# Two group-normalised self-attention blocks over a batch of images

A Trainium2 kernel in raw Bass, and a series of changes to it. Each change is traced through the code, then its result is given.

Each engine walks one schedule: a `head`, then `images + 1` rounds of gaps, in which tables of pieces name the gap where the tensor, scalar and vector engines each do their share. Block 0 runs one `score` and one `exp` per gap for the image of the round, while block 1 of earlier images runs as tiles of `score1`, `max1`, `exp1`, `turn` and `pv1`. `bank_uses` replays the tensor engine's order and gives every short product a PSUM bank, with the `bank_full` and `bank_free` counts that its users wait for; half 0 of the query and key products, except `("k0", 0, 0)`, shares bank 2 with `acc`. The SP queue loads `xin` and the three slots of `x1`, stacks the split queries and keys, and stores results; the Pool engine forms running sums and `x1`. Order between engines comes only from semaphores.

## The inputs

The reference program's inputs, by name, type and shape:

~~~text
x: float32 [16, 128, 32, 32]
L0_conv_gn_scale: float32 [128]
L0_conv_gn_bias: float32 [128]
L0_conv_Wq: float32 [128, 128]
L0_conv_bq: float32 [128]
L0_conv_Wk: float32 [128, 128]
L0_conv_bk: float32 [128]
L0_conv_Wv: float32 [128, 128]
L0_conv_bv: float32 [128]
L0_conv_Wp: float32 [128, 128]
L0_conv_bp: float32 [128]
L1_conv_gn_w: float32 [128]
L1_conv_gn_b: float32 [128]
L1_conv_qkv_w: float32 [384, 128]
L1_conv_qkv_b: float32 [384]
L1_conv_proj_w: float32 [128, 128]
L1_conv_proj_b: float32 [128]
~~~

## The kernel

This version passes the check below. Parts that the changes do not touch are left out, as marked.

~~~python
from contextlib import ExitStack
import math
import concourse.bass as bass
from concourse import mybir
F32 = mybir.dt.float32
F32R = mybir.dt.float32r
ALU = mybir.AluOpType
ACT = mybir.ActivationFunctionType
AX = mybir.AxisListType
C = 128
N = 1024
HALF = 512
KT = N // C
HEADS = 4
DH = C // HEADS
SPLIT = 3 * DH
STEPS = 2 * KT
NVEC = 12
RING = 4
SCALE = 1.0 / math.sqrt(C)
EPS = (1e-6, 1e-5)
WQ, WK, WV, WP = range(4)
GAMMA, BETA, BQ, BK, BV, BP = range(6)
GAPS = 4 * STEPS
MAXES = 2 * KT * HEADS
FIRST = MAXES // 2
def folded(pieces):
    out = []
    for name, arg, offset, *at in pieces:
        for back in range(4):
            here = [g - GAPS * back if g is not None and g // GAPS == back else None for g in at]
            if any(g is not None for g in here):
                out.append((name, arg, offset - back, *here))
    return out
TILE_GAPS, TILE_FIRST = 8, 41
def tile_pieces(t, first):
    return [("score1", (t, 0), 0, first, None, None),
            ("score1", (t, 1), 0, first + 1, None, None),
# ... lines 39 to 47 left out
VALUES = [("pv", n, 0, 8 * n + 11, None, None) for n in range(STEPS // 2)]
MAX_EARLY = (
# ... lines 50 to 52 left out
MAX_LATE = (
# ... lines 54 to 56 left out
MAX_AT = sorted([(g, 0) for g in MAX_EARLY] + [(g, 1) for g in MAX_LATE])
EARLY_MAX = [("max", n, 1, g, None, g) for n, (g, late) in enumerate(MAX_AT) if not late]
LATE_MAX = [("max", n, 1, g, None, g) for n, (g, late) in enumerate(MAX_AT) if late]
SHIFTS = [
# ... lines 61 to 70 left out
CHAIN = [
# ... lines 72 to 74 left out
    ("sums", 1, 0, GAPS + 7, GAPS + 7, None), ("recip", (1, 0), 0, None, None, GAPS + 10),
    ("recip", (1, 1), 0, None, None, GAPS + 11), ("recip", (1, 2), 0, None, None, GAPS + 15),
    ("recip", (1, 3), 0, None, None, GAPS + 15), ("proj", 1, 0, GAPS + 19, None, GAPS + 19),
    ("stats1", 1, 0, None, None, GAPS + 20), ("mean1", 0, 0, GAPS + 22, None, GAPS + 22),
    ("var1", 0, 0, GAPS + 23, None, GAPS + 24), ("affine1", 0, 0, None, None, GAPS + 27),
    ("norm1", 0, 0, None, GAPS + 31, None), ("q1", 0, 0, GAPS + 36, GAPS + 36, GAPS + 37),
    ("q1", 1, 0, GAPS + 36, GAPS + 36, GAPS + 37), ("k1", 0, 0, GAPS + 38, GAPS + 38, GAPS + 39),
    ("k1", 1, 0, GAPS + 38, GAPS + 38, GAPS + 39), ("v1", 0, 0, GAPS + 40, GAPS + 40, None),
    ("v1", 1, 0, GAPS + 41, GAPS + 41, None),
]
ROUND = folded(EARLY_MAX + BLOCK1 + VALUES + CHAIN + NEXT0 + SHIFTS + LATE_MAX)
ADD_THEN = {
    2: (("scale", 1, -1),), 4: (("form", 0, 0),), 6: (("rstd", 1, -1),), 20: (("rstd", 0, 2), ("scale", 0, 0),),
}
HEAD = [
    ("norm0", 0, 0, None, 0, None), ("stats0", 0, 1, None, None, 0),
    ("q0", 0, 0, 1, 1, 1), ("k0", 0, 0, 2, 2, 2), ("mean0", 0, 1, 3, None, 3), ("k0", 1, 0, 4, 4, 4),
    ("q0", 1, 0, 5, 5, 5), ("var0", 0, 1, 6, None, 6),
] + [("max", n, 0, 10 + n, None, 10 + n) for n in range(FIRST)] + [
    ("v0", 0, 0, 18, 18, None), ("v0", 1, 0, 19, 19, None), ("affine0", 0, 1, None, None, 20),
    ("gather", 0, 0, None, None, 10 + FIRST), ("shift", 0, 0, 11 + FIRST, None, 11 + FIRST)]
HEAD_GAPS = 12 + FIRST
FIRST_MAX = [*range(4), *(g for g in range(10, 24) for _ in range(2))]
ROUND_FIRST = [p for p in ROUND if (p[0] not in ("max", "gather", "shift") or p[2]) and p[:3] != ("pv", 0, 0)] + [
    ("pv", 0, 0, 8, None, None)] + [
    ("max", FIRST + n, 0, g, None, g) for n, g in enumerate(FIRST_MAX)] + [
    ("gather", 1, 0, None, None, 24), ("shift", 1, 0, 25, None, 25)]
END_AT = {(KT - 5 + n, -2): g for n, g in enumerate((1, 9, 18, 27, 36))}
END_AT.update({(0, -1): 46, (1, -1): 55})
def end_tile_pieces(t, offset, first):
    return [("score1", (t, 0), offset, first, None, None), ("score1", (t, 1), offset, first + 1, None, None),
            ("max1", t, offset, None, None, first + 1), ("exp1", t, offset, None, first + 1, None),
            ("rinv", t, offset, None, None, first + 3), ("turn", t, offset, first + 4, first + 4, None),
            ("pv1a", t, offset, first + 7, first + 8, None), ("pv1b", t, offset, first + 8, None, None)]
TILE_PIECES = ("score1", "max1", "exp1", "rinv", "turn", "pv1a", "pv1b")
END_PIECES = [("out", 1, -2, 45, None, 45), ("pv", 0, 0, 8, None, None)] + [
    (name, arg, -1, g, g, g) for name, arg, g in (("q1", 0, 38), ("q1", 1, 38), ("k1", 0, 40), ("k1", 1, 40))] + [
    ("v1", 0, -1, 45, 45, None), ("v1", 1, -1, 45, 45, None)]
ROUND_END = [p for p in ROUND if p[0] not in TILE_PIECES and p[:3] not in [q[:3] for q in END_PIECES]] + [
    p for (t, offset), first in END_AT.items() for p in end_tile_pieces(t, offset, first)] + END_PIECES
DIRECT = 2
LAST_TILE, LAST_FIRST, LAST_SPACE = 2, 3, 4
def last_tile_pieces(t, offset, first):
    return [("score1", (t, 0), offset, first, None, None), ("score1", (t, 1), offset, first, None, None),
            ("max1", t, offset, None, None, first), ("exp1", t, offset, None, first + 1, None),
            ("rinv", t, offset, None, None, first + 2), ("turn", t, offset, first + 5, first + 5, None),
            ("pv1a", t, offset, first + 10, first + 10, None), ("pv1b", t, offset, first + 10, None, None)]
def tile_of(piece):
    return piece[1][0] if piece[0] == "score1" else piece[1]
LAST_TILES = [(t, -2) for t in range(LAST_TILE, KT)] + [(t, -1) for t in range(KT)]
LAST_AT = {tile: LAST_FIRST + LAST_SPACE * n for n, tile in enumerate(LAST_TILES)}
LAST_BLOCK1 = [p for tile in LAST_TILES for p in last_tile_pieces(*tile, LAST_AT[tile])]
LAST_CHAIN = [
    ("save", 1, -1, None, 4, None), ("sums", 1, -1, 4, 4, None), ("recip", (1, 0), -1, None, None, 5),
    ("recip", (1, 1), -1, None, None, 5), ("recip", (1, 2), -1, None, None, 8), ("recip", (1, 3), -1, None, None, 8),
    ("proj", 1, -1, 14, None, 14), ("stats1", 1, -1, None, None, 14),
    ("mean1", 0, -1, 16, None, 15), ("var1", 0, -1, 17, None, 16), ("affine1", 0, -1, None, None, 17),
    ("norm1", 0, -1, None, 18, None),
    ("q1", 0, -1, 22, 22, 22), ("q1", 1, -1, 22, 22, 22), ("k1", 0, -1, 24, 24, 24), ("k1", 1, -1, 24, 24, 24),
    ("v1", 0, -1, 34, 34, None), ("v1", 1, -1, 34, 34, None),
]
ROUND_LAST = [p for p in folded(VALUES) if p[2] == -1] + LAST_CHAIN + LAST_BLOCK1 + [
    ("out", 0, -2, LAST_AT[3, -2] + 11, None, LAST_AT[3, -2] + 11),
    ("out", 1, -2, LAST_AT[KT - 1, -2] + 11, None, LAST_AT[KT - 1, -2] + 11),
    ("out", 0, -1, LAST_AT[3, -1] + 11, None, LAST_AT[3, -1] + 11),
    ("out", 1, -1, LAST_AT[KT - 1, -1] + 11, None, LAST_AT[KT - 1, -1] + 11),
]
LAST_GAPS = LAST_AT[KT - 1, -1] + 12
PE, SC, VE = 3, 4, 5
BANKED = {"max": VE, "q0": VE, "k0": VE, "q1": VE, "k1": VE, "v0": SC, "v1": SC, "mean0": VE, "var0": VE, "mean1": VE,
          "var1": VE, "shift": VE, "sums": SC, "proj": VE, "out": VE}
IN_ACC = ("q0", "k0", "q1", "k1")
def rounds_of(images):
    return [("head", 0, HEAD_GAPS)] + [("round", i, GAPS if i < images else LAST_GAPS) for i in range(images + 1)]
def pieces_of(kind, i, engine, gap, images):
    table = (HEAD if kind == "head" else ROUND_FIRST if i == 0 else ROUND_END if i == images - 1
             else ROUND_LAST if i == images else ROUND)
    return [(p[0], p[1], i + p[2]) for p in table if p[engine] == gap and 0 <= i + p[2] < images]
def all_pieces(engine, images):
    out, before = [], 0
    for kind, i, gaps in rounds_of(images):
        out += [(piece, before + gap) for gap in range(gaps) for piece in pieces_of(kind, i, engine, gap, images)]
        before += gaps
    return out
def in_head(piece):
    return head_maximum(piece) or (piece[2] == 0 and piece[0] in ("q0", "k0", "v0"))
def head_maximum(piece):
    return piece[0] == "max" and piece[2] == 0 and piece[1] < FIRST
BANKS = 5
FIRST_PIECES = [(("mean0", 0, 0), -1), (("var0", 0, 0), -1)]
def bank_uses(images):
    back = {VE: dict(all_pieces(VE, images)), SC: dict(all_pieces(SC, images))}
    uses, counts, last, free = {}, [[0, 0] for _ in range(BANKS)], [None] * BANKS, [(-1, 0)] * BANKS
    for piece, _ in FIRST_PIECES + all_pieces(PE, images):
        if piece[0] in BANKED:
            shared = (0, 1, 3, 4) if in_head(piece) else (0, 1)
            in_acc = piece[0] in IN_ACC and piece[1] == 0 and piece != ("k0", 0, 0)
            b = 2 if in_acc else min(shared, key=lambda n: free[n])
            uses[piece] = (b, sum(counts[b]), counts[b][0], counts[b][1], last[b])
            last[b] = BANKED[piece[0]]
            free[b] = (back[last[b]].get(piece, -1), len(uses))
            counts[b][0 if last[b] == VE else 1] += 1
    return uses
def bass_two_attention_blocks(nc, x, weights, vectors, constants, out):
    images = x.shape[0]
    x_dram = x.rearrange("b c h w -> b c (h w)")
    out_dram = out.rearrange("b c h w -> b c (h w)")
    uses = bank_uses(images)
    TWO_SETS = KT * (images - 2) + LAST_TILE
    def bank_of(piece):
        return uses[piece][0]
    def filled(piece):
        return uses[piece][1] + 1
    def given_back(piece):
        return uses[piece][2 if BANKED[piece[0]] == VE else 3] + 1
    def tile_set(j, t):
        return (t - LAST_TILE) % 2 if KT * j + t >= TWO_SETS else 0
    def tiles_before(j, t):
        T = KT * j + t
        return T if T <= TWO_SETS else T - 1
    def block_of(i, half, kt):
        return i * 2 * (KT - 1) + half * (KT - 1) + kt - 1
    def ring_slot(i, half, kt):
        return block_of(i, half, kt) % RING
    with ExitStack() as ctx:
        def sb(name, shape, dt=F32):
            return ctx.enter_context(nc.sbuf_tensor(name, shape, dt))
        def ps(name, shape, dt=F32):
            return ctx.enter_context(nc.psum_tensor(name, shape, dt))
        def sem(name):
            return ctx.enter_context(nc.semaphore(name))
# ... lines 206 to 241 left out
        DIFF, NEGMEAN, VARIN, VAREPS, RSTD, GAIN, OFFSET = range(7)
        parts_dram = nc.dram_tensor("parts_dram", (4, C, N), F32).ap()
# ... lines 244 to 257 left out
        GN_STEPS = 5
# ... lines 259 to 265 left out
        STACK_DMAS = 3
# ... lines 267 to 272 left out
        ADDS = 2 * (KT - 1)
# ... lines 274 to 285 left out
        PREP_PE, PREP_VE = 4, 9
        def w(b, which):
            return wts[:, 4 * b + which, :]
        def vec(b, which):
            return vecs[:, 6 * b + which:6 * b + which + 1]
        identity = consts[:, 0, :]
        def max_of(n):
            return n // FIRST * 4 + n // 4 % 4, n // 16 % 2, n % 4
        def halves(h):
            return slice(HALF * h, HALF * (h + 1))
        def tile(t):
            return slice(C * t, C * (t + 1))
        def head(h):
            return slice(DH * h, DH * (h + 1))
        def score_bank(i, index):
            return scores[:, (4 * STEPS * i + index) % 3, :]
        def q_half(i, half):
            return (2 * i + half) % 3
        def score1_pair(j, t):
            return scores[:, 0:2, :].rearrange("p b n -> p (b n)") if tile_set(j, t) else scores1[:, :]
        def out1(j, t):
            return scores[:, 2, 0:C] if KT * j + t >= TWO_SETS else scores1[:, 0:C]
        def probs1_of(j, t):
            return probs[:, 0, 0:2, :].rearrange("p h n -> p (h n)") if tile_set(j, t) else probs1[:, :]
        def turned_of(j, t):
            return probs[:, 0, 2:4, :].rearrange("p h n -> p (h n)") if tile_set(j, t) else turned[:, :]
        def hi_count(b, which, half, i):
            order = ((0, 0), (1, 0), (1, 1), (0, 1)) if (b, i) == (0, 0) else ((0, 0), (0, 1), (1, 0), (1, 1))
            return 4 * i + order.index((which, half)) + 1
        def has0(i):
            return 0 <= i < images
        block = ctx.enter_context(nc.Block())
        @block.sync
        def _(sp):
            sp.dma_start(xin[:, :], x_dram[0]).then_inc(xin_loaded, 16)
            sp.dma_start(wts[:, :, :], weights).then_inc(const_loaded, 16)
            sp.dma_start(x1[:, 1, :], x_dram[1]).then_inc(x1_loaded, 16)
            def load_x(i):
                sp.wait_ge(norm_done[0], i)
                sp.dma_start(xin[:, :], x_dram[i]).then_inc(xin_loaded, 16)
            def put_parts(i):
                for n, which in enumerate(("q0", "k0")):
                    sp.wait_ge(hi_done[0], max(hi_count(0, n, half, i) for half in range(2)))
                    sp.dma_start(parts_dram[2 * n], part[2 * n][:, :].bitcast(F32)).then_inc(parts_out[n], 16)
                    for piece in [(which, h, i) for h in range(2)]:
                        sp.wait_ge(bank_free[bank_of(piece)][VE], given_back(piece))
                    sp.dma_start(parts_dram[2 * n + 1], part[2 * n + 1][:, :].bitcast(F32)).then_inc(parts_out[n], 16)
            def stack_queries(i, half):
                sp.wait_ge(parts_out[0], 32 * (i + 1))
                if 2 * i + half >= 3:
                    sp.wait_ge(score_full, 4 * KT * (2 * i + half - 2) + (half == 0))
                for group, k in enumerate((0, 1, 0)):
                    sp.dma_start(qs[DH * group:DH * (group + 1), q_half(i, half), :, :].bitcast(F32),
                                 parts_dram[k][:, halves(half)].rearrange("(h r) n -> r h n", h=HEADS)).then_inc(
                                     stacked_q[half], 16)
            def stack_keys(i, half):
                sp.wait_ge(parts_out[1], 32 * (i + 1))
                for group, k in enumerate((2, 2, 3)):
                    sp.dma_start(ks[DH * group:DH * (group + 1), i % 2, :, halves(half)].bitcast(F32),
                                 parts_dram[k][:, halves(half)].rearrange("(h r) n -> r h n", h=HEADS)).then_inc(
                                     stacked_k[half], 16)
            def load_shift(i, half):
                piece = ("shift", half, i)
                sp.wait_ge(bank_free[bank_of(piece)][VE], given_back(piece))
                sp.dma_start(qs[SPLIT:SPLIT + 1, q_half(i, half), :, :].rearrange(
                    "p h (t n) -> p (h t) n", n=C).bitcast(F32), neg[:, :].bitcast(F32)).then_inc(shift_loaded, 16)
            def store(i, half):
                piece = ("out", half, i)
                sp.wait_ge(bank_free[bank_of(piece)][VE], given_back(piece))
                sp.dma_start(out_dram[i][:, halves(half)], x1[:, i % 3, halves(half)]).then_inc(stored, 16)
            load_x(1)
            put_parts(0)
            stack_queries(0, 0)
            stack_keys(0, 0)
            stack_keys(0, 1)
            stack_queries(0, 1)
            load_shift(0, 0)
            for i in (0, 2):
                sp.dma_start(x1[:, i, :], x_dram[i]).then_inc(x1_loaded, 16)
            for i in range(images):
                if has0(i + 2):
                    load_x(i + 2)
                if has0(i + 1):
                    put_parts(i + 1)
                    stack_queries(i + 1, 0)
                    stack_keys(i + 1, 0)
                    stack_keys(i + 1, 1)
                if i >= 2:
                    store(i - 2, 0)
                load_shift(i, 1)
                if has0(i + 1):
                    stack_queries(i + 1, 1)
                if i >= 2:
                    store(i - 2, 1)
                if i >= 2 and has0(i + 1):
                    sp.wait_ge(stored, 32 * (i - 1))
                    sp.dma_start(x1[:, (i + 1) % 3, :], x_dram[i + 1]).then_inc(x1_loaded, 16)
                if has0(i + 1):
                    load_shift(i + 1, 0)
            for i in range(images - 2, images):
                for half in range(2):
                    store(i, half)
            sp.wait_ge(stored, 32 * images)
        @block.gpsimd
        def _(pool):
            pool.memset(ones[:, :], 1.0).then_inc(prep_pool, 1)
            pool.wait_ge(prep_pool, 1)
            pool.memset(minus_half[:, :], -0.5).then_inc(prep_pool, 1)
            pool.wait_ge(prep_pool, 2)
            def rstd(b, i):
                piece = (f"var{b}", 0, i)
                pool.wait_ge(bank_free[bank_of(piece)][VE], given_back(piece))
                pool.tensor_tensor(gn[b][:, RSTD:RSTD + 1], gn[b][:, VAREPS:VAREPS + 1], minus_half[:, :],
                                   ALU.pow).then_inc(rstd_done[b], 1)
            def form_x1(i):
                pool.wait_ge(x1_loaded, 16 * max(i + 1, 3))
                pool.tensor_scalar(x1[:, i % 3, :], x1[:, i % 3, :], math.sqrt(0.5), proj_bias[:, 0:1], ALU.mult,
                                   ALU.add).then_inc(x1_formed, 1)
            def scale(half, i):
                pool.wait_ge(recip_done, 4 * (2 * i + half + 1))
                pool.wait_ge(saved, 2 * i + half + 1)
                pool.tensor_tensor(mix[:, halves(half)], mix[:, halves(half)], rb[:, halves(half)],
                                   ALU.mult).then_inc(scaled, 1)
            def add(i, half, kt, two):
                pool.wait_ge(exp_done, 4 * (STEPS * i + KT * half + kt) + 2 * two + 2)
                total = sum0[:, half, 2 * two:2 * two + 2, :]
                if kt == 1:
                    pool.wait_ge(pv_done, STEPS * i + KT * half + 1)
                else:
                    pool.wait_ge(added[two], block_of(i, half, kt))
                pool.tensor_tensor(total, total, probs[:, ring_slot(i, half, kt), 2 * two:2 * two + 2, :],
                                   ALU.add).then_inc(added[two], 1)
            rstd(0, 0)
            pool.wait_ge(rstd_done[0], 1)
            pool.memset(ks[SPLIT:C, :, :, :].bitcast(F32), 1.0).then_inc(prep_pool, 1)
            pool.wait_ge(prep_pool, 3)
            rstd(0, 1)
            pool.wait_ge(prep_ve, PREP_VE)
            for i in range(images):
                for n in range(2 * ADDS - (2 * DIRECT if i == images - 1 else 0)):
# ... lines 426 to 438 left out
        def _(act):
# ... lines 440 to 455 left out
            def save(i, half):
                act.wait_ge(pv_done, STEPS * i + KT * (half + 1))
                if i:
                    piece = ("proj", half, i - 1)
                    act.wait_ge(bank_full[bank_of(piece)], filled(piece))
                act.copy(mix[:, halves(half)], acc[:, :]).then_inc(saved, 1)
            def exp1(j, t):
                act.wait_ge(negmax_done, KT * j + t + 1)
                if KT * j + t:
                    act.wait_ge(turned_full, tiles_before(j, t))
                act.activation(probs1_of(j, t), score1_pair(j, t), ACT.Exp, bias=negmax[:, t:t + 1],
                               accum_out=rowsum[:, t:t + 1]).then_inc(exp1_done, 1)
            def evict(j, t):
                act.wait_ge(turned_full, KT * j + t + 1)
                if KT * j + t:
                    act.wait_ge(pv1_done, tiles_before(j, t))
                act.copy(turned_of(j, t), score1_pair(j, t)).then_inc(evicted, 1)
            def oevict(j, t):
                act.wait_ge(pv1_done, KT * j + t + 1)
                act.wait_ge(rinv_done, KT * j + t + 1)
                if j:
                    before = ("out", t // 4, j - 1)
                    act.wait_ge(bank_full[bank_of(before)], filled(before))
                act.activation(mixed1[:, t, :], out1(j, t), ACT.Identity,
                               scale=rowinv[:, t:t + 1]).then_inc(oevicted, 1)
            def norm(b, i):
                act.wait_ge(affine_done[b], i + 1)
                if b == 0 and i == 1:
                    act.wait_ge(xin_loaded, 16 * (i + 1))
                before = ("v1", 1, i - 3) if b == 0 else ("v0", 1, min(i + 2, images - 1))
                if before[2] >= 0:
                    act.wait_ge(bank_full[bank_of(before)], filled(before))
                elif i:
                    before = ("v0", 1, i - 1)
                    act.wait_ge(bank_full[bank_of(before)], filled(before))
                src = xin[:, :] if b == 0 else x1[:, i % 3, :]
                act.activation(xh[:, :], src, ACT.Identity, bias=gn[b][:, OFFSET:OFFSET + 1],
                               scale=gn[b][:, GAIN:GAIN + 1]).then_inc(norm_done[b], 1)
            def high(b, which, half, i):
                piece = ("qk"[which] + str(b), half, i)
                p = bank_of(piece)
                act.wait_ge(bank_full[p], filled(piece))
                if (which, half) == (0, 0) and i and b == 0:
                    if i == 1:
                        act.wait_ge(rowmax_done, 1)
                    for stacked in (*stacked_q, *stacked_k):
                        act.wait_ge(stacked, 16 * STACK_DMAS * i)
                elif (which, half) == (0, 0) and i:
                    act.wait_ge(score1_full, 2 * KT * i)
                bias = bq_scaled[:, b:b + 1] if which == 0 else vec(b, BK)
                act.activation((part, part1)[b][2 * which][:, halves(half)], banks[p][:, :], ACT.Identity,
                               bias=bias).then_inc(hi_done[b], 1)
            def value(b, half, i):
                piece = (f"v{b}", half, i)
# ... lines 510 to 518 left out
            def row_sums(i, half):
                piece = ("sums", half, i)
                p = bank_of(piece)
                act.wait_ge(bank_full[p], filled(piece))
                if i:
                    act.wait_ge(scaled, 2 * i + half - 1)
                act.copy(rb[:, halves(half)], banks[p][:, :]).then_inc(bank_free[p][SC], 1)
# ... lines 526 to 530 left out
            for kind, i, gaps in rounds_of(images):
                for gap in range(gaps):
                    if kind == "round" and has0(i):
                        exp(i, gap)
                    for name, arg, img in pieces_of(kind, i, SC, gap, images):
# ... lines 536 to 541 left out
                        elif name == "save":
                            save(img, arg)
                        elif name in ("norm0", "norm1"):
                            norm(int(name[-1]), img)
                        elif name in ("q0", "q1", "k0", "k1"):
                            high(int(name[-1]), "qk".index(name[0]), arg, img)
                        elif name in ("v0", "v1"):
                            value(int(name[-1]), arg, img)
                        elif name == "sums":
                            row_sums(img, arg)
        @block.vector
        def _(dve):
            def col(b, n):
                return gn[b][:, n:n + 1]
            def half_stats(b, half, i):
                if b == 1:
                    piece = ("proj", half, i)
                    dve.wait_ge(bank_free[bank_of(piece)][VE], given_back(piece))
                elif half == 0:
                    dve.wait_ge(x1_loaded if i == 1 else xin_loaded, 16 if i == 1 else 16 * (i + 1))
                src = x1[:, i % 3, :] if b or i == 1 else xin[:, :]
                dve.bn_stats(stats[b][:, half, :], src[:, halves(half)]).then_inc(gn_step[b], 1)
                if half:
                    dve.wait_ge(gn_step[b], GN_STEPS * i + 2)
                    dve.bn_aggr(mv[b][:, :], stats[b][:, :, :]).then_inc(gn_step[b], 1)
            def group_mean(b, i):
                piece = (f"mean{b}", 0, i)
                p = bank_of(piece)
                dve.wait_ge(bank_full[p], filled(piece))
                dve.tensor_tensor(col(b, DIFF), mv[b][:, 0:1], banks[p][:, 0:1], ALU.subtract)
# ... lines 572 to 576 left out
            def group_var(b, i):
                piece = (f"var{b}", 0, i)
                p = bank_of(piece)
                dve.wait_ge(bank_full[p], filled(piece))
                dve.tensor_scalar(col(b, VAREPS), banks[p][:, 0:1], EPS[b], None,
                                  ALU.add).then_inc(bank_free[p][VE], 1)
            def affine(b, i):
                dve.wait_ge(rstd_done[b], i + 1)
                dve.tensor_scalar(col(b, GAIN), col(b, RSTD), vec(b, GAMMA), None, ALU.mult).then_inc(gn_step[b], 1)
                dve.wait_ge(gn_step[b], GN_STEPS * (i + 1))
                dve.tensor_scalar(col(b, OFFSET), col(b, NEGMEAN), col(b, GAIN), vec(b, BETA), ALU.mult,
                                  ALU.add).then_inc(affine_done[b], 1)
            def low(b, which, half, i):
                piece = ("qk"[which] + str(b), half, i)
                p = bank_of(piece)
                hi, lo = (part, part1)[b][2 * which:2 * which + 2]
                dve.wait_ge(hi_done[b], hi_count(b, which, half, i))
                bias = bq_scaled[:, b:b + 1] if which == 0 else vec(b, BK)
                dve.scalar_tensor_tensor(out=lo[:, halves(half)], in0=banks[p][:, :], scalar=bias,
                                         in1=hi[:, halves(half)].bitcast(F32), op0=ALU.add,
                                         op1=ALU.subtract).then_inc(bank_free[p][VE], 1)
            def maximum(n, i):
                piece = ("max", n, i)
                p = bank_of(piece)
                t, half, h = max_of(n)
                dve.wait_ge(bank_full[p], filled(piece))
                dve.tensor_reduce(halfmax[:, h, t, half:half + 1], banks[p][:, :], AX.X,
                                  ALU.max).then_inc(bank_free[p][VE], 1)
            def gather(half, i):
                for n in range(2):
                    piece = ("max", FIRST * (half + 1) - 1 - n, i)
                    dve.wait_ge(bank_free[bank_of(piece)][VE], given_back(piece))
                tiles = slice(KT // 2 * half, KT // 2 * (half + 1))
                dve.tensor_reduce(rowmax[:, half, :].rearrange("p (h t) -> p h t", h=HEADS),
                                  halfmax[:, :, tiles, :], AX.X, ALU.max).then_inc(rowmax_done, 1)
            def shift(half, i):
                piece = ("shift", half, i)
# ... lines 614 to 619 left out
            def recip(half, quarter, i):
                if quarter == 0:
                    piece = ("sums", half, i)
                    dve.wait_ge(bank_free[bank_of(piece)][SC], given_back(piece))
                cut = rb[:, HALF * half + C * quarter:HALF * half + C * (quarter + 1)]
                dve.reciprocal(cut, cut).then_inc(recip_done, 1)
# ... lines 626 to 632 left out
            def max1(j, t):
                dve.wait_ge(score1_full, 2 * (KT * j + t + 1))
                dve.tensor_reduce(negmax[:, t:t + 1], score1_pair(j, t), AX.X, ALU.max,
                                  negate=True).then_inc(negmax_done, 1)
            def rinv(j, t):
                dve.wait_ge(exp1_done, KT * j + t + 1)
                dve.reciprocal(rowinv[:, t:t + 1], rowsum[:, t:t + 1]).then_inc(rinv_done, 1)
# ... lines 640 to 696 left out
        def _(pe):
            def score(i, index):
                n, h = divmod(index, 4)
                half, kt = divmod(n, KT)
                if i == 0 and index == 0:
                    pe.wait_ge(prep_pool, 3)
                if kt == 0 and h == 0:
                    pe.wait_ge(shift_loaded, 16 * (2 * i + half + 1))
                    pe.wait_ge(stacked_q[half], 16 * STACK_DMAS * (i + 1))
                    for keys in range(2):
                        pe.wait_ge(stacked_k[keys], 16 * STACK_DMAS * (i + 1))
                if 4 * STEPS * i + index >= 3:
                    pe.wait_ge(exp_done, 4 * STEPS * i + index - 2)
                pe.matmul(score_bank(i, index), ks[0:SPLIT + 1, i % 2, h, tile(kt)],
                          qs[0:SPLIT + 1, q_half(i, half), h, :], start=True, stop=True).then_inc(score_full, 1)
            def pv(i, n):
                half, kt = divmod(n, KT)
                if n == 0:
                    piece = ("v0", 1, i)
                    pe.wait_ge(bank_free[bank_of(piece)][SC], given_back(piece))
                if kt == 0:
                    if 2 * i + half:
                        pe.wait_ge(saved, 2 * i + half)
                    piece = ("k0", 0, i + 1) if half == 0 else ("k1", 0, i - 1)
                    if has0(piece[2]):
                        pe.wait_ge(bank_free[2][VE], given_back(piece))
                pe.wait_ge(exp_done, 4 * (STEPS * i + n + 1))
                for h in range(HEADS):
                    src = sum0[:, half, h, :] if kt == 0 else probs[:, ring_slot(i, half, kt), h, :]
                    mm = pe.matmul(acc[head(h), :], v0[:, i % 2, kt, head(h)], src, start=kt == 0, stop=kt == KT - 1,
                                   tile_position=(0, DH * h))
                mm.then_inc(pv_done, 1)
            def score1(j, t, half):
                if t == 0 and half == 0:
                    for piece in [(which, h, j) for which in ("q1", "k1") for h in range(2)]:
                        pe.wait_ge(bank_free[bank_of(piece)][VE], given_back(piece))
                    if j == 0:
                        for n in range(FIRST):
                            pe.wait_ge(bank_free[bank_of(("max", n, 0))][VE], given_back(("max", n, 0)))
                T = KT * j + t
                if half == 0 and T == TWO_SETS + 1:
                    pe.wait_ge(exp_done, 4 * STEPS * images)
                elif half == 0 and T:
                    pe.wait_ge(oevicted if T <= TWO_SETS else evicted, tiles_before(j, t))
                q_hi, q_lo, k_hi, k_lo = part1
                dst = score1_pair(j, t)[:, halves(half)]
                pe.matmul(dst, q_hi[:, tile(t)], k_hi[:, halves(half)], start=True, stop=False)
                pe.matmul(dst, q_hi[:, tile(t)], k_lo[:, halves(half)], start=False, stop=False)
                pe.matmul(dst, q_lo[:, tile(t)], k_hi[:, halves(half)], start=False,
                          stop=True).then_inc(score1_full, 1)
            def turn(j, t):
                pe.wait_ge(exp1_done, KT * j + t + 1)
                for kt in range(KT):
                    mm = pe.transpose(score1_pair(j, t)[:, tile(kt)], probs1_of(j, t)[:, tile(kt)], identity)
                mm.then_inc(turned_full, 1)
            def pv1(j, t, part_of):
                if part_of == 0:
                    if t == 0:
                        before = ("v1", 1, j)
                        pe.wait_ge(bank_free[bank_of(before)][SC], given_back(before))
                    pe.wait_ge(evicted, KT * j + t + 1)
                    if KT * j + t > TWO_SETS:
                        pe.wait_ge(oevicted, KT * j + t)
                for kt in range(4 * part_of, 4 * part_of + 4):
                    mm = pe.matmul(out1(j, t), turned_of(j, t)[:, tile(kt)], v1[:, kt, :], start=kt == 0,
                                   stop=kt == KT - 1)
                if part_of == 1:
                    mm.then_inc(pv1_done, 1)
            def work(piece):
                name, arg, i = piece
                p, n, by_ve, by_sc, last = uses[piece]
                if n:
                    pe.wait_ge(bank_free[p][last], by_ve if last == VE else by_sc)
                if p == 2 and (name == "q1" or i):
                    pe.wait_ge(saved, 2 * (i - 1) if name[-1] == "0" else min(2 * i + 3, 2 * images))
                dst = banks[p]
                b = int(name[-1]) if name[-1] in "01" else 0
                if name == "max":
                    t, half, h = max_of(arg)
                    if head_maximum(piece):
                        if arg in (0, FIRST // 2):
                            for part_of in (("q0", 0, 0), ("k0", half, 0)):
                                pe.wait_ge(bank_free[bank_of(part_of)][VE], given_back(part_of))
                        for n, (q, k) in enumerate(((0, 2), (0, 3), (1, 2))):
                            mm = pe.matmul(dst[:, :], part[q][head(h), tile(t)], part[k][head(h), halves(half)],
                                           start=n == 0, stop=n == 2, tile_position=(DH * h, 0))
                        mm.then_inc(bank_full[p], 1)
                        return
                    if arg % FIRST == 0:
                        pe.wait_ge(stacked_q[arg // FIRST], 16 * STACK_DMAS * (i + 1))
                    if arg in (0, FIRST // 2) or (arg, i) == (FIRST, 0):
                        pe.wait_ge(stacked_k[half], 16 * STACK_DMAS * (i + 1))
                    mm = pe.matmul(dst[:, :], qs[0:SPLIT, q_half(i, arg // FIRST), h, tile(t % 4)],
                                   ks[0:SPLIT, i % 2, h, halves(half)], start=True, stop=True)
                elif name[0] in "qk":
                    pe.wait_ge(norm_done[b], i + 1)
                    weight = wq_scaled[:, b, :] if name[0] == "q" else w(b, WK)
                    mm = pe.matmul(dst[:, :], weight, xh[:, halves(arg)], start=True, stop=True)
                elif name in ("v0", "v1"):
                    weight = w(0, WV) if b == 0 else wv_proj[:, :]
                    for t in range(4):
                        mm = pe.matmul(dst[:, tile(t)], xh[:, tile(4 * arg + t)], weight, start=True, stop=True)
                elif name in ("mean0", "mean1"):
                    pe.wait_ge(gn_step[b], GN_STEPS * i + 3)
                    mm = pe.matmul(dst[:, 0:1], consts[:, 1 + b, :], mv[b][:, 0:1], start=True, stop=True)
                elif name in ("var0", "var1"):
                    pe.wait_ge(gn_step[b], GN_STEPS * i + 4)
                    mm = pe.matmul(dst[:, 0:1], consts[:, 1 + b, :], gn[b][:, VARIN:VARIN + 1], start=True, stop=True)
                elif name == "shift":
                    pe.wait_ge(rowmax_done, 2 * i + arg + 1)
                    mm = pe.transpose(dst[0:HEADS * KT // 2, 0:C], rowmax[:, arg, :], identity)
                elif name == "sums":
                    direct = range(KT - DIRECT, KT) if (i, arg) == (images - 1, 1) else ()
                    for two in range(2):
                        pe.wait_ge(added[two], (KT - 1) * (2 * i + arg + 1) - len(direct))
                    for kt in (0, *direct):
                        for h in range(HEADS):
                            src = probs[:, ring_slot(i, arg, kt), h, :] if kt else sum0[:, arg, h, :]
                            mm = pe.matmul(dst[head(h), :], ones[:, :], src, start=kt == 0,
                                           stop=kt == (direct[-1] if direct else 0), tile_position=(0, DH * h))
                elif name == "proj":
                    pe.wait_ge(scaled, 2 * i + arg + 1)
                    mm = pe.matmul(dst[:, :], wp_scaled[:, :], mix[:, halves(arg)], start=True, stop=True)
                elif name == "out":
                    pe.wait_ge(oevicted, KT * i + 4 * (arg + 1))
                    for t in range(4):
                        mm = pe.transpose(dst[:, tile(t)], mixed1[:, 4 * arg + t, :], identity)
                mm.then_inc(bank_full[p], 1)
            pe.wait_ge(const_loaded, 48)
# ... lines 826 to 830 left out
            pe.wait_ge(prep_ve, 6)
            pe.matmul(scores1[:, HALF:HALF + C], wv_turned[:, :], w(1, WP), start=True, stop=True).then_inc(prep_pe, 1)
            pe.wait_ge(prep_ve, PREP_VE)
            for kind, i, gaps in rounds_of(images):
                for gap in range(gaps):
                    if kind == "round" and has0(i):
                        score(i, gap)
                    for piece in pieces_of(kind, i, PE, gap, images):
                        name, arg, img = piece
                        if name == "pv":
                            pv(img, 2 * arg)
                            pv(img, 2 * arg + 1)
                        elif name == "score1":
                            score1(img, *arg)
                        elif name in ("pv1a", "pv1b"):
                            pv1(img, arg, "ab".index(name[-1]))
                        elif name == "turn":
                            turn(img, arg)
                        else:
                            work(piece)
def kernel(**inputs):
    import numpy as np
    import concourse.bacc as bacc
    from concourse.bass_utils import run_bass_kernel_spmd as run
    a = {k: np.ascontiguousarray(v) for k, v in inputs.items()}
    wq1, wk1, wv1 = a["L1_conv_qkv_w"].reshape(3, C, C)
    weights = np.ascontiguousarray(np.stack(
        [a["L0_conv_Wq"], a["L0_conv_Wk"], a["L0_conv_Wv"], a["L0_conv_Wp"],
         wq1.T, wk1.T, wv1.T, a["L1_conv_proj_w"].T], axis=1))
    bq1, bk1, bv1 = a["L1_conv_qkv_b"].reshape(3, C)
    vectors = np.ascontiguousarray(np.stack(
        [a["L0_conv_gn_scale"], a["L0_conv_gn_bias"], a["L0_conv_bq"], a["L0_conv_bk"], a["L0_conv_bv"],
         a["L0_conv_bp"], a["L1_conv_gn_w"], a["L1_conv_gn_b"], bq1, bk1, bv1, a["L1_conv_proj_b"]], axis=1))
    channel = np.arange(C)
    constants = np.stack(
        [np.eye(C)] + [(channel[:, None] // g == channel[None, :] // g) / g for g in (C // 32, C // 8)],
        axis=1).astype(np.float32)
    arrays = {"x_dram": a["x"], "weights_dram": weights, "vectors_dram": vectors,
              "constants_dram": np.ascontiguousarray(constants)}
    nc = bacc.Bacc("TRN2", target_bir_lowering=False, num_devices=1)
    args = [nc.dram_tensor(n, v.shape, mybir.dt.from_np(v.dtype), kind="ExternalInput").ap() for n, v in arrays.items()]
    out = nc.dram_tensor("out_0_dram", a["x"].shape, F32, kind="ExternalOutput").ap()
    bass_two_attention_blocks(nc, *args, out)
    return run(nc, [arrays], core_ids=[0]).results[0]["out_0_dram"]
~~~

## The check

Each version is built for the chip and then run in the instruction-level simulator with its race detector on. The run must end, and the outputs must be finite and agree with the reference within bounds. A version can fail by a data race (a PSUM bank conflict among them), a semaphore race, a deadlock, NaN or inf, wrong values, a read of memory that it has not written, or a refusal by the build. The simulator fills memory that was never written with NaN and refuses most reads of bytes that still belong to an earlier tile.

## Change 1, to the kernel above

~~~diff
--- before.py
+++ after.py
@@ -147,8 +147,7 @@
 def rounds_of(images):
     return [("head", 0, HEAD_GAPS)] + [("round", i, GAPS if i < images else LAST_GAPS) for i in range(images + 1)]
 def pieces_of(kind, i, engine, gap, images):
-    table = (HEAD if kind == "head" else ROUND_FIRST if i == 0 else ROUND_END if i == images - 1
-             else ROUND_LAST if i == images else ROUND)
+    table = HEAD if kind == "head" else ROUND_FIRST if i == 0 else ROUND_LAST if i == images else ROUND
     return [(p[0], p[1], i + p[2]) for p in table if p[engine] == gap and 0 <= i + p[2] < images]
 def all_pieces(engine, images):
     out, before = [], 0
~~~

The change drops `ROUND_END` from `pieces_of`, so the round of the last image follows the ordinary `ROUND` table. Two things are to be checked: whether `ROUND` followed by `ROUND_LAST` issues every block-1 tile piece of image `images - 2` exactly once, and whether the order of `score1` calls still matches the `score1_full` counts and the buffers selected through `TWO_SETS`.

`ROUND_END` begins image `images - 3` at tile `KT - 5`, which is 3, so the `ROUND` before it issues tiles 0, 1 and 2 at offset -1. Used for round `images - 1`, `ROUND` therefore issues tiles 0, 1 and 2 of image `images - 2`. `LAST_TILES` then starts that image at `LAST_TILE`, 2. Tile 2 is issued twice.

Tile 2 has T = `KT * (images - 2) + 2`, exactly `TWO_SETS`, so `out1` returns `scores[:, 2, 0:C]`, a bank that `score_bank` gives to every third score. Its `pv1` waits for `evicted`, and `KT * j + t > TWO_SETS` is false. The wait for all of `exp_done` stands in `score1` at `TWO_SETS + 1`: gap 7 of `ROUND_LAST`, ahead of tile 2's `pv1a` at gap 13 there.

Now tile 2 starts at gap 57 of the round still issuing scores. `score` waits only for exps three back, and `evicted` covers the scalar engine only through that eviction. An `exp` released by a newer score reads bank 2 with nothing ordering it against `pv1`'s writes, a collision under the Trainium skill (PSUM — Partial Sum Buffer). The repeated tile comes a round later, so this is met first.

Verdict: it fails with a data race.

Result: the version failed with a data race.

~~~text
PsumBankConflict: PSUM bank conflict (core 0): Activation READ(scores) and the earlier PE WRITE(scores) both use PSUM bank 2, partitions 0-31, and nothing orders them: the earlier instruction is PE instruction #6388 and engine Activation is only synchronized with PE instructions through #6386. Two engines may not access one 2048-byte PSUM bank within the same 32-partition quadrant at the same time, reads included and whether or not their bytes overlap (here partitions 0-127 on PE and 0-127 on Activation): the bank is one single-ported RAM per partition and the hardware does not arbitrate. On trn2 the NEFF runs to completion and NRT reports TRAINIUM_NC_ERROR_TYPE_PSUM_COLLISION (NRT_EXEC_COMPLETED_WITH_ERR, code 1004), a colliding read can return corrupted data and a colliding Activation or DVE write is mostly dropped; measured for every pairing of a PE write, an Activation read or write and a DVE read or write in one block, clean across quadrants and across banks. Order the two with a semaphore wait, or put them on different banks. (neuron-cc's scheduler fences such pairs, in a pass concourse does not run; Tile serializes the accesses to each PSUM bank.)
[cut]
~~~

## Change 2, to the kernel above

~~~diff
--- before.py
+++ after.py
@@ -156,8 +156,6 @@
         out += [(piece, before + gap) for gap in range(gaps) for piece in pieces_of(kind, i, engine, gap, images)]
         before += gaps
     return out
-def in_head(piece):
-    return head_maximum(piece) or (piece[2] == 0 and piece[0] in ("q0", "k0", "v0"))
 def head_maximum(piece):
     return piece[0] == "max" and piece[2] == 0 and piece[1] < FIRST
 BANKS = 5
@@ -167,9 +165,8 @@
     uses, counts, last, free = {}, [[0, 0] for _ in range(BANKS)], [None] * BANKS, [(-1, 0)] * BANKS
     for piece, _ in FIRST_PIECES + all_pieces(PE, images):
         if piece[0] in BANKED:
-            shared = (0, 1, 3, 4) if in_head(piece) else (0, 1)
-            in_acc = piece[0] in IN_ACC and piece[1] == 0 and piece != ("k0", 0, 0)
-            b = 2 if in_acc else min(shared, key=lambda n: free[n])
+            shared = (0, 1, 3, 4) if head_maximum(piece) else (0, 1)
+            b = 2 if piece[0] in IN_ACC and piece[1] == 0 else min(shared, key=lambda n: free[n])
             uses[piece] = (b, sum(counts[b]), counts[b][0], counts[b][1], last[b])
             last[b] = BANKED[piece[0]]
             free[b] = (back[last[b]].get(piece, -1), len(uses))
~~~

The change removes `in_head`, so image 0's `q0`, `k0` and `v0` use banks 0 and 1, except half 0 of `q0` and `k0`, which both use bank 2. Two things are to be checked: whether `k0` half 0 overwrites bank 2 only after `low` has read `q0` from it, and whether the `bank_free` waits on banks 0 and 1 form no cycle in the head.

`("q0", 0, 0)` takes bank 2 at gap 1 as its first user in `bank_uses`, and `("k0", 0, 0)` takes it at gap 2 with one vector-engine use before it. `work` therefore waits for `bank_free[2][VE]` at 1, which `low` of q half 0 raises when it completes. That `low` has waited for `hi_done[0]` at 1, so `high` has read the bank too. `high` of k half 0 then waits for `bank_full` at 2, and `low` for `hi_done[0]` at 2. Both readers of q finish before k is written.

On banks 0 and 1, image 0's `mean0` and `var0` come first. `mean0` of image 1 takes bank 0 at gap 3, `("k0", 1, 0)` bank 1 at gap 4, `("q0", 1, 0)` bank 0 at gap 5 and `var0` of image 1 bank 1 at gap 6. Their waits are for image 0's mean, image 0's variance, `group_mean` at vector gap 3 and `low` at vector gap 4.

`v0` at gaps 18 and 19 takes banks 0 and 1, awaiting maxima freed at vector gaps 16 and 17. Every tensor-engine wait points to an earlier gap, and scalar and vector pieces need products of their own gap or earlier. No cycle forms.

Verdict: it passes the check.

Result: the version passed the check.

## Change 3, to the kernel above

~~~diff
--- before.py
+++ after.py
@@ -96,24 +96,23 @@
 HEAD_GAPS = 12 + FIRST
 FIRST_MAX = [*range(4), *(g for g in range(10, 24) for _ in range(2))]
 ROUND_FIRST = [p for p in ROUND if (p[0] not in ("max", "gather", "shift") or p[2]) and p[:3] != ("pv", 0, 0)] + [
-    ("pv", 0, 0, 8, None, None)] + [
+    ("pv_a", 0, 0, 5, None, None), ("pv_b", 0, 0, 11, None, None)] + [
     ("max", FIRST + n, 0, g, None, g) for n, g in enumerate(FIRST_MAX)] + [
     ("gather", 1, 0, None, None, 24), ("shift", 1, 0, 25, None, 25)]
-END_AT = {(KT - 5 + n, -2): g for n, g in enumerate((1, 9, 18, 27, 36))}
-END_AT.update({(0, -1): 46, (1, -1): 55})
 def end_tile_pieces(t, offset, first):
     return [("score1", (t, 0), offset, first, None, None), ("score1", (t, 1), offset, first + 1, None, None),
             ("max1", t, offset, None, None, first + 1), ("exp1", t, offset, None, first + 1, None),
             ("rinv", t, offset, None, None, first + 3), ("turn", t, offset, first + 4, first + 4, None),
-            ("pv1a", t, offset, first + 7, first + 8, None), ("pv1b", t, offset, first + 8, None, None)]
+            ("pv1a", t, offset, first + 6, first + 7, None), ("pv1b", t, offset, first + 7, None, None)]
+END_AT = {(n % KT, n // KT - 2): TILE_FIRST + TILE_GAPS * n - GAPS for n in range(3, 3 + KT)}
 TILE_PIECES = ("score1", "max1", "exp1", "rinv", "turn", "pv1a", "pv1b")
-END_PIECES = [("out", 1, -2, 45, None, 45), ("pv", 0, 0, 8, None, None)] + [
-    (name, arg, -1, g, g, g) for name, arg, g in (("q1", 0, 38), ("q1", 1, 38), ("k1", 0, 40), ("k1", 1, 40))] + [
-    ("v1", 0, -1, 45, 45, None), ("v1", 1, -1, 45, 45, None)]
-ROUND_END = [p for p in ROUND if p[0] not in TILE_PIECES and p[:3] not in [q[:3] for q in END_PIECES]] + [
+END_PIECES = [("out", 0, -2, 16, None, 16), ("pv_a", 0, 0, 5, None, None), ("pv_b", 0, 0, 11, None, None),
+              ("affine1", 0, -1, None, None, 30), ("norm1", 0, -1, None, 33, None)]
+ROUND_END = [p for p in ROUND if p[0] not in TILE_PIECES and p[:3] != ("pv", 0, 0)
+             and p[:3] not in [q[:3] for q in END_PIECES]] + [
     p for (t, offset), first in END_AT.items() for p in end_tile_pieces(t, offset, first)] + END_PIECES
 DIRECT = 2
-LAST_TILE, LAST_FIRST, LAST_SPACE = 2, 3, 4
+LAST_TILE, LAST_FIRST, LAST_SPACE = 3, 3, 4
 def last_tile_pieces(t, offset, first):
     return [("score1", (t, 0), offset, first, None, None), ("score1", (t, 1), offset, first, None, None),
             ("max1", t, offset, None, None, first), ("exp1", t, offset, None, first + 1, None),
@@ -161,6 +160,7 @@
 def head_maximum(piece):
     return piece[0] == "max" and piece[2] == 0 and piece[1] < FIRST
 BANKS = 5
+NOT_IN_ACC = (("k0", 0, 0), ("q0", 0, 1), ("k0", 0, 1))
 FIRST_PIECES = [(("mean0", 0, 0), -1), (("var0", 0, 0), -1)]
 def bank_uses(images):
     back = {VE: dict(all_pieces(VE, images)), SC: dict(all_pieces(SC, images))}
@@ -168,7 +168,7 @@
     for piece, _ in FIRST_PIECES + all_pieces(PE, images):
         if piece[0] in BANKED:
             shared = (0, 1, 3, 4) if in_head(piece) else (0, 1)
-            in_acc = piece[0] in IN_ACC and piece[1] == 0 and piece != ("k0", 0, 0)
+            in_acc = piece[0] in IN_ACC and piece[1] == 0 and piece not in NOT_IN_ACC
             b = 2 if in_acc else min(shared, key=lambda n: free[n])
             uses[piece] = (b, sum(counts[b]), counts[b][0], counts[b][1], last[b])
             last[b] = BANKED[piece[0]]
@@ -718,7 +718,7 @@
                     if 2 * i + half:
                         pe.wait_ge(saved, 2 * i + half)
                     piece = ("k0", 0, i + 1) if half == 0 else ("k1", 0, i - 1)
-                    if has0(piece[2]):
+                    if has0(piece[2]) and piece not in NOT_IN_ACC:
                         pe.wait_ge(bank_free[2][VE], given_back(piece))
                 pe.wait_ge(exp_done, 4 * (STEPS * i + n + 1))
                 for h in range(HEADS):
@@ -837,8 +837,9 @@
                         score(i, gap)
                     for piece in pieces_of(kind, i, PE, gap, images):
                         name, arg, img = piece
-                        if name == "pv":
+                        if name in ("pv", "pv_a"):
                             pv(img, 2 * arg)
+                        if name in ("pv", "pv_b"):
                             pv(img, 2 * arg + 1)
                         elif name == "score1":
                             score1(img, *arg)
@@ -846,7 +847,7 @@
                             pv1(img, arg, "ab".index(name[-1]))
                         elif name == "turn":
                             turn(img, arg)
-                        else:
+                        elif name in BANKED:
                             work(piece)
 def kernel(**inputs):
     import numpy as np
~~~

The change splits the first `pv` piece in two, respaces the block-1 tiles of `ROUND_END`, raises `LAST_TILE` to 3 and moves image 1's half-0 `q0` and `k0` out of bank 2. Two things are to be checked: whether every piece of the tiles in `END_AT` falls in a gap that is issued, and whether `pv` may write `acc` without the wait that `NOT_IN_ACC` skips.

`END_AT` runs n from 3 to 10 with first gap `41 + 8 * n - 64`. For n = 10 that is tile 2 at offset -1, first gap 57. `end_tile_pieces` then puts `pv1a` at tensor gap 63 and scalar gap 64, and `pv1b` at tensor gap 64. A round issues `range(gaps)` with `GAPS` = 64, so gaps 0 to 63, and these entries do not pass through `folded`. That tile's `pv1b` and the scalar half of its `pv1a` are never issued.

`acc` is bank 2, whose one earlier user in `bank_uses` is `("q0", 0, 0)`. The first head maximum waits for that piece's `bank_free`, so `pv` of image 0 may skip the wait for `("k0", 0, 1)`, which now lives in bank 0 or 1.

The lost tile has T = `KT * (images - 2) + 2`. With `LAST_TILE` 3, `TWO_SETS` is T + 1, and the next `score1`, tile 3 in `ROUND_LAST`, waits for `oevicted` at T + 1. Tiles 0 to T - 1 supply T increments. Any further `oevict` waits for `pv1_done` of at least T + 1, which only another `pv1b` raises, and the next one stands behind this `score1` on the tensor queue. `max1` of tile 3 waits for `score1_full` likewise. Nothing moves again.

Verdict: it deadlocks.

Result: the version deadlocked.

~~~text
DeadlockException: Deadlock detected!
simulate(): machine quiescent with 27 timeline(s) still parked — deadlock:
  core 0 I-10784: parked on SemWait { wait: SyncWait { sync_type: semaphore, id: 148, ant_name: Some("score1_full"), wait_mode: sem_ge_imm, wait_value: Some(232), wait_reg: None }, receive_overhead_ns: 7 }
  core 0 I-10786: parked on DeviceAcquire { device: Engine { engine: DVE, component: WAIT_STAGE }, role: OTHER, parts: DeviceParts { mask: 65535, mode: 0 } }
  core 0 I-10787: parked on DeviceAcquire { device: Engine { engine: DVE, component: WAIT_STAGE }, role: OTHER, parts: DeviceParts { mask: 65535, mode: 0 } }
  core 0 I-10789: parked on DeviceAcquire { device: Engine { engine: DVE, component: WAIT_STAGE }, role: OTHER, parts: DeviceParts { mask: 65535, mode: 0 } }
[cut]
~~~

## Change 4, to the kernel above

~~~diff
--- before.py
+++ after.py
@@ -96,24 +96,23 @@
 HEAD_GAPS = 12 + FIRST
 FIRST_MAX = [*range(4), *(g for g in range(10, 24) for _ in range(2))]
 ROUND_FIRST = [p for p in ROUND if (p[0] not in ("max", "gather", "shift") or p[2]) and p[:3] != ("pv", 0, 0)] + [
-    ("pv", 0, 0, 8, None, None)] + [
+    ("pv_a", 0, 0, 5, None, None), ("pv_b", 0, 0, 11, None, None)] + [
     ("max", FIRST + n, 0, g, None, g) for n, g in enumerate(FIRST_MAX)] + [
     ("gather", 1, 0, None, None, 24), ("shift", 1, 0, 25, None, 25)]
-END_AT = {(KT - 5 + n, -2): g for n, g in enumerate((1, 9, 18, 27, 36))}
-END_AT.update({(0, -1): 46, (1, -1): 55})
 def end_tile_pieces(t, offset, first):
     return [("score1", (t, 0), offset, first, None, None), ("score1", (t, 1), offset, first + 1, None, None),
             ("max1", t, offset, None, None, first + 1), ("exp1", t, offset, None, first + 1, None),
             ("rinv", t, offset, None, None, first + 3), ("turn", t, offset, first + 4, first + 4, None),
-            ("pv1a", t, offset, first + 7, first + 8, None), ("pv1b", t, offset, first + 8, None, None)]
+            ("pv1a", t, offset, first + 6, first + 7, None), ("pv1b", t, offset, first + 7, None, None)]
+END_AT = {(n % KT, n // KT - 2): TILE_FIRST + TILE_GAPS * n - GAPS for n in range(3, 3 + KT)}
 TILE_PIECES = ("score1", "max1", "exp1", "rinv", "turn", "pv1a", "pv1b")
-END_PIECES = [("out", 1, -2, 45, None, 45), ("pv", 0, 0, 8, None, None)] + [
-    (name, arg, -1, g, g, g) for name, arg, g in (("q1", 0, 38), ("q1", 1, 38), ("k1", 0, 40), ("k1", 1, 40))] + [
-    ("v1", 0, -1, 45, 45, None), ("v1", 1, -1, 45, 45, None)]
-ROUND_END = [p for p in ROUND if p[0] not in TILE_PIECES and p[:3] not in [q[:3] for q in END_PIECES]] + [
-    p for (t, offset), first in END_AT.items() for p in end_tile_pieces(t, offset, first)] + END_PIECES
+END_PIECES = [("out", 0, -2, 16, None, 16), ("pv_a", 0, 0, 5, None, None), ("pv_b", 0, 0, 11, None, None),
+              ("affine1", 0, -1, None, None, 30), ("norm1", 0, -1, None, 33, None)]
+ROUND_END = [p for p in ROUND if p[0] not in TILE_PIECES and p[:3] != ("pv", 0, 0)
+             and p[:3] not in [q[:3] for q in END_PIECES]] + END_PIECES
+END_TILES = folded([p for (t, offset), first in END_AT.items() for p in end_tile_pieces(t, offset, first)])
 DIRECT = 2
-LAST_TILE, LAST_FIRST, LAST_SPACE = 2, 3, 4
+LAST_TILE, LAST_FIRST, LAST_SPACE = 3, 3, 4
 def last_tile_pieces(t, offset, first):
     return [("score1", (t, 0), offset, first, None, None), ("score1", (t, 1), offset, first, None, None),
             ("max1", t, offset, None, None, first), ("exp1", t, offset, None, first + 1, None),
@@ -122,7 +121,7 @@
 def tile_of(piece):
     return piece[1][0] if piece[0] == "score1" else piece[1]
 LAST_TILES = [(t, -2) for t in range(LAST_TILE, KT)] + [(t, -1) for t in range(KT)]
-LAST_AT = {tile: LAST_FIRST + LAST_SPACE * n for n, tile in enumerate(LAST_TILES)}
+LAST_AT = {tile: LAST_FIRST + LAST_SPACE * n + 3 * (tile[1] == -1) for n, tile in enumerate(LAST_TILES)}
 LAST_BLOCK1 = [p for tile in LAST_TILES for p in last_tile_pieces(*tile, LAST_AT[tile])]
 LAST_CHAIN = [
     ("save", 1, -1, None, 4, None), ("sums", 1, -1, 4, 4, None), ("recip", (1, 0), -1, None, None, 5),
@@ -130,10 +129,12 @@
     ("proj", 1, -1, 14, None, 14), ("stats1", 1, -1, None, None, 14),
     ("mean1", 0, -1, 16, None, 15), ("var1", 0, -1, 17, None, 16), ("affine1", 0, -1, None, None, 17),
     ("norm1", 0, -1, None, 18, None),
-    ("q1", 0, -1, 22, 22, 22), ("q1", 1, -1, 22, 22, 22), ("k1", 0, -1, 24, 24, 24), ("k1", 1, -1, 24, 24, 24),
+    ("q1", 0, -1, 20, 20, 20), ("q1", 1, -1, 20, 20, 20), ("k1", 0, -1, 22, 22, 22), ("k1", 1, -1, 22, 22, 22),
     ("v1", 0, -1, 34, 34, None), ("v1", 1, -1, 34, 34, None),
 ]
-ROUND_LAST = [p for p in folded(VALUES) if p[2] == -1] + LAST_CHAIN + LAST_BLOCK1 + [
+LATER = [p for p in END_TILES if p[2] == -2 and tile_of(p) < LAST_TILE]
+ROUND_END += [p for p in END_TILES if p not in LATER]
+ROUND_LAST = LATER + [p for p in folded(VALUES) if p[2] == -1] + LAST_CHAIN + LAST_BLOCK1 + [
     ("out", 0, -2, LAST_AT[3, -2] + 11, None, LAST_AT[3, -2] + 11),
     ("out", 1, -2, LAST_AT[KT - 1, -2] + 11, None, LAST_AT[KT - 1, -2] + 11),
     ("out", 0, -1, LAST_AT[3, -1] + 11, None, LAST_AT[3, -1] + 11),
@@ -161,6 +162,7 @@
 def head_maximum(piece):
     return piece[0] == "max" and piece[2] == 0 and piece[1] < FIRST
 BANKS = 5
+NOT_IN_ACC = (("k0", 0, 0), ("q0", 0, 1), ("k0", 0, 1))
 FIRST_PIECES = [(("mean0", 0, 0), -1), (("var0", 0, 0), -1)]
 def bank_uses(images):
     back = {VE: dict(all_pieces(VE, images)), SC: dict(all_pieces(SC, images))}
@@ -168,7 +170,7 @@
     for piece, _ in FIRST_PIECES + all_pieces(PE, images):
         if piece[0] in BANKED:
             shared = (0, 1, 3, 4) if in_head(piece) else (0, 1)
-            in_acc = piece[0] in IN_ACC and piece[1] == 0 and piece != ("k0", 0, 0)
+            in_acc = piece[0] in IN_ACC and piece[1] == 0 and piece not in NOT_IN_ACC
             b = 2 if in_acc else min(shared, key=lambda n: free[n])
             uses[piece] = (b, sum(counts[b]), counts[b][0], counts[b][1], last[b])
             last[b] = BANKED[piece[0]]
@@ -718,7 +720,7 @@
                     if 2 * i + half:
                         pe.wait_ge(saved, 2 * i + half)
                     piece = ("k0", 0, i + 1) if half == 0 else ("k1", 0, i - 1)
-                    if has0(piece[2]):
+                    if has0(piece[2]) and piece not in NOT_IN_ACC:
                         pe.wait_ge(bank_free[2][VE], given_back(piece))
                 pe.wait_ge(exp_done, 4 * (STEPS * i + n + 1))
                 for h in range(HEADS):
@@ -837,8 +839,9 @@
                         score(i, gap)
                     for piece in pieces_of(kind, i, PE, gap, images):
                         name, arg, img = piece
-                        if name == "pv":
+                        if name in ("pv", "pv_a"):
                             pv(img, 2 * arg)
+                        if name in ("pv", "pv_b"):
                             pv(img, 2 * arg + 1)
                         elif name == "score1":
                             score1(img, *arg)
@@ -846,7 +849,7 @@
                             pv1(img, arg, "ab".index(name[-1]))
                         elif name == "turn":
                             turn(img, arg)
-                        else:
+                        elif name in BANKED:
                             work(piece)
 def kernel(**inputs):
     import numpy as np
~~~

The change splits the first `pv` piece, respaces the end tiles with `folded`, carries leftovers in `LATER`, and takes image 1's half-0 `q0` and `k0` off bank 2. Two things are to be checked: whether `ROUND_END` and `ROUND_LAST` together issue each tile piece once and in the order the semaphores count, and whether `acc` is free when `pv` skips its wait for `NOT_IN_ACC`.

`END_AT` gives first gaps 1, 9, 17, 25 and 33 to tiles 3 to 7 at offset -2, and 41, 49 and 57 to tiles 0 to 2 at offset -1. Only tile 2 passes gap 63: `folded` leaves `pv1a` at tensor gap 63 and moves its scalar half and `pv1b` to gap 0, offset -2. `LATER` selects exactly those two, as every other offset -2 piece has tile 3 or more. `ROUND_LAST` issues them at gap 0 for the same image `images - 2`, then starts at tile 3, gap 3. Each piece runs once, and `pv1_done` and `oevicted` reach `TWO_SETS`, the count that tile 3's `score1` awaits.

In `bank_uses`, bank 2 has one user before `pv` of image 0: `("q0", 0, 0)`. The first head maximum on the tensor queue waits for its `bank_free`, so both readers are done before `acc` is written.

Image 1's half-0 `q0` and `k0` now take bank 0 or 1. The next users of bank 2 are image 2's `q0` and `k0`, which wait for `saved` at 2, and image 0's `q1`, which waits for 3. Both halves of image 0 have left `acc` by then, so the skipped wait guards nothing. In `ROUND_LAST` the last image's `q1` and `k1` move to gaps 20 and 22, behind tile 7's `score1` at gap 19 and ahead of the next tile's at gap 26.

Verdict: it passes the check.

Result: the version passed the check.

## Change 5, on top of change 4

~~~diff
--- before.py
+++ after.py
@@ -103,7 +103,7 @@
     return [("score1", (t, 0), offset, first, None, None), ("score1", (t, 1), offset, first + 1, None, None),
             ("max1", t, offset, None, None, first + 1), ("exp1", t, offset, None, first + 1, None),
             ("rinv", t, offset, None, None, first + 3), ("turn", t, offset, first + 4, first + 4, None),
-            ("pv1a", t, offset, first + 6, first + 7, None), ("pv1b", t, offset, first + 7, None, None)]
+            ("pv1a", t, offset, first + 7, first + 7, None), ("pv1b", t, offset, first + 7, None, None)]
 END_AT = {(n % KT, n // KT - 2): TILE_FIRST + TILE_GAPS * n - GAPS for n in range(3, 3 + KT)}
 TILE_PIECES = ("score1", "max1", "exp1", "rinv", "turn", "pv1a", "pv1b")
 END_PIECES = [("out", 0, -2, 16, None, 16), ("pv_a", 0, 0, 5, None, None), ("pv_b", 0, 0, 11, None, None),
@@ -482,8 +482,6 @@
                                scale=rowinv[:, t:t + 1]).then_inc(oevicted, 1)
             def norm(b, i):
                 act.wait_ge(affine_done[b], i + 1)
-                if b == 0 and i == 1:
-                    act.wait_ge(xin_loaded, 16 * (i + 1))
                 before = ("v1", 1, i - 3) if b == 0 else ("v0", 1, min(i + 2, images - 1))
                 if before[2] >= 0:
                     act.wait_ge(bank_full[bank_of(before)], filled(before))
@@ -560,8 +558,8 @@
                     piece = ("proj", half, i)
                     dve.wait_ge(bank_free[bank_of(piece)][VE], given_back(piece))
                 elif half == 0:
-                    dve.wait_ge(x1_loaded if i == 1 else xin_loaded, 16 if i == 1 else 16 * (i + 1))
-                src = x1[:, i % 3, :] if b or i == 1 else xin[:, :]
+                    dve.wait_ge(xin_loaded, 16 * (i + 1))
+                src = xin[:, :] if b == 0 else x1[:, i % 3, :]
                 dve.bn_stats(stats[b][:, half, :], src[:, halves(half)]).then_inc(gn_step[b], 1)
                 if half:
                     dve.wait_ge(gn_step[b], GN_STEPS * i + 2)
~~~

The change moves the end tiles' `pv1a` one gap later on the tensor engine, takes image 1's statistics from `xin`, and drops a `xin_loaded` wait from `norm`. Two things are to be checked: whether `affine_done[0]` alone orders `norm` of image 1 after its load into `xin`, and whether a `pv1a` folded into the next round still runs once, between its `turn` and `pv1b`.

`half_stats` of image 1 now waits for `xin_loaded` at 32, the count after `load_x(1)`. That wait stands on the vector queue at `HEAD` gap 0; `affine0` of image 1 stands on the same in-order queue at gap 20. `norm(0, 1)` waits for `affine_done[0]` at 2, which therefore rises only after the load has landed, and the removed wait added no order. `load_x(1)` itself needs `norm_done[0]` at 1, from image 0, whose mean and variance precede the tables. `load_x(2)` waits for `norm_done[0]` at 2, so `xin` is kept for both readers.

For tile 2 at offset -1 the first gap is 57, so `pv1a` is at 64 on both engines and `pv1b` at 64. `folded` turns both into gap 0, offset -2, and `LATER` carries them into `ROUND_LAST` in list order, `pv1a` before `pv1b`. `turn` stays at gap 61 of `ROUND_END`. Each runs once, with image `images - 2`.

`pv1a` still waits for `evicted` of its tile. The next `score1` into `scores1` is at gap 3 of `ROUND_LAST`, behind a wait for this tile's `oevicted`. Other tiles have `pv1a` listed first within one gap.

Verdict: it passes the check.

Result: the version passed the check.

## Change 6, on top of change 4

~~~diff
--- before.py
+++ after.py
@@ -720,7 +720,7 @@
                     if 2 * i + half:
                         pe.wait_ge(saved, 2 * i + half)
                     piece = ("k0", 0, i + 1) if half == 0 else ("k1", 0, i - 1)
-                    if has0(piece[2]) and piece not in NOT_IN_ACC:
+                    if has0(piece[2]):
                         pe.wait_ge(bank_free[2][VE], given_back(piece))
                 pe.wait_ge(exp_done, 4 * (STEPS * i + n + 1))
                 for h in range(HEADS):
~~~

The change makes `pv` wait on `bank_free[2][VE]` for its `k0` or `k1` piece even when that piece is listed in `NOT_IN_ACC`. Two things are to be checked: whether the `given_back` count of `("k0", 0, 1)` is one that bank 2 reaches before `pv` of image 0 must start, and whether the pieces used for the other waits are all assigned to bank 2 by `bank_uses`.

In the version it starts from, `NOT_IN_ACC` keeps `("k0", 0, 1)` out of bank 2, so `bank_uses` gives it bank 0 or 1, and `given_back` counts vector-engine uses of that bank. Before it, bank 0 has served `mean0` of images 0 and 1 and `var0` of image 1, and bank 1 has served `var0` and `("q0", 1, 0)` of image 0. The count is at least 3, but `pv` applies it to `bank_free[2][VE]`. Bank 2 has had one such use, `("q0", 0, 0)`, so that semaphore stands at 1.

The other waits name `("k0", 0, i + 1)` from image 2 on and `("k1", 0, i - 1)`. Those are half-0 pieces of `IN_ACC`, all on bank 2, so their counts fit.

`pv(0, 0)` comes at gap 5 of round 0 and stops the tensor engine. Raising `bank_free[2][VE]` takes another product in bank 2: the next ones are image 2's `q0` and `k0`, which await `saved` at 2, and image 0's `q1`, placed at `GAPS + 36`. All lie behind `pv(0, 0)` on the tensor queue, and `saved` needs `pv_done`, which `pv` itself raises. Scores stop, so `exp` starves, and the Pool's first `add` waits for `pv_done` at 1. The circle is closed.

Verdict: it deadlocks.

Result: the version deadlocked.

~~~text
DeadlockException: Deadlock detected!
simulate(): machine quiescent with 30 timeline(s) still parked — deadlock:
  core 0 I-11083: parked on SemWait { wait: SyncWait { sync_type: semaphore, id: 116, ant_name: Some("bank_free_ve2"), wait_mode: sem_ge_imm, wait_value: Some(14), wait_reg: None }, receive_overhead_ns: 12 }
  core 0 I-2268: parked on SemWait { wait: SyncWait { sync_type: semaphore, id: 140, ant_name: Some("score_full"), wait_mode: sem_ge_imm, wait_value: Some(7), wait_reg: None }, receive_overhead_ns: 8 }
  core 0 I-2270: parked on DeviceAcquire { device: Engine { engine: Activation, component: WAIT_STAGE }, role: OTHER, parts: DeviceParts { mask: 65535, mode: 0 } }
  core 0 I-2272: parked on DeviceAcquire { device: Engine { engine: Activation, component: WAIT_STAGE }, role: OTHER, parts: DeviceParts { mask: 65535, mode: 0 } }
[cut]
~~~

## Change 7, on top of change 4

~~~diff
--- before.py
+++ after.py
@@ -361,9 +361,9 @@
             stack_keys(0, 0)
             stack_keys(0, 1)
             stack_queries(0, 1)
+            for i in range(3):
+                sp.dma_start(x1[:, i, :], x_dram[i]).then_inc(x1_loaded, 16)
             load_shift(0, 0)
-            for i in (0, 2):
-                sp.dma_start(x1[:, i, :], x_dram[i]).then_inc(x1_loaded, 16)
             for i in range(images):
                 if has0(i + 2):
                     load_x(i + 2)
@@ -400,7 +400,7 @@
                 pool.tensor_tensor(gn[b][:, RSTD:RSTD + 1], gn[b][:, VAREPS:VAREPS + 1], minus_half[:, :],
                                    ALU.pow).then_inc(rstd_done[b], 1)
             def form_x1(i):
-                pool.wait_ge(x1_loaded, 16 * max(i + 1, 3))
+                pool.wait_ge(x1_loaded, 16 * (i + 1))
                 pool.tensor_scalar(x1[:, i % 3, :], x1[:, i % 3, :], math.sqrt(0.5), proj_bias[:, 0:1], ALU.mult,
                                    ALU.add).then_inc(x1_formed, 1)
             def scale(half, i):
~~~

The change issues loads of all three `x1` slots before `load_shift(0, 0)`, keeping the earlier load of slot 1, and lowers the `x1_loaded` count in `form_x1`. Two things are to be checked: whether `x1_loaded` reaching `16 * (i + 1)` implies that slot `i % 3` holds image `i`, and whether the second write of `x1[:, 1, :]` is ordered against `half_stats` of image 1.

`x1_loaded` gains 16 from the early load of slot 1 and 48 from the new loop. It stands at 64 before the image loop, and image `i` from 3 on brings it to `16 * (i + 2)`. `form_x1(i)` waits for `16 * (i + 1)`, one load short, so this count alone does not show what the slot holds.

`half_stats` of image 1 reads slot 1 at vector gap 0 after the early load. SP reaches the second write only after `put_parts(0)` has awaited `bank_free` for both `q0` halves; half 1's `low` is at vector gap 5, behind the statistics.

`ADD_THEN` ties `form` of image `i` to that image's adds, each awaiting `exp_done` above `64 * i`. `score(i, 0)` has then passed `shift_loaded` at `16 * (2 * i + 1)`. SP issues each `x1` load before `load_shift` of that image's half 0. Per the Trainium skill (DMA: Bandwidth & Descriptors), an SDMA engine's semaphore increment lands after all its earlier writes. The 128-partition load and the 16-row shift both divide over 16 engines, so the shift's full count covers the slot.

Verdict: it passes the check.

Result: the version passed the check.
